# A change to a kernel

A Trainium2 kernel in raw Bass. Each change is traced through the code before it is run; then its result is given, and at the end why.

## The inputs

From the reference program:

~~~python
kernel_name = 'mk_macaron_d1_jaxref_r8_c6a4de'
~~~

The reference program's inputs, by name, type and shape:

~~~text
L0_attn_x: float32 [8, 1024, 128]
L0_attn_Wq: float32 [128, 128]
L0_attn_Wk: float32 [128, 128]
L0_attn_Wv: float32 [128, 128]
L0_attn_Wo: float32 [128, 128]
L0_attn_bo: float32 [128]
L0_ffn_Wg: float32 [8, 128, 512]
L0_ffn_Wu: float32 [8, 128, 512]
L0_ffn_Wd: float32 [8, 512, 128]
~~~

## The kernel

This version passes the check below. Parts that the changes do not touch are left out, as marked.

~~~python
from collections import defaultdict
from contextlib import ExitStack
import concourse.bass as bass
from concourse import mybir
P = 128
F32 = mybir.dt.float32
F16 = mybir.dt.float16
I32 = mybir.dt.int32
ALU = mybir.AluOpType
ACT = mybir.ActivationFunctionType
AX = mybir.AxisListType
LN_EPS = 1e-5
ATT_EPS = 1e-5
HEADS = 16
W_EXP = 4
MIN_EXP = 40
H_EXP = 2 * (7 + W_EXP + 1) - 15
# ... lines 18 to 24 stand in the diff
SPARE = 680
def macaron_program(nc, x_d, wq_d, wk_d, wv_d, wo_d, bo_d, wg_d, wu_d, wd_d, out_d):
    B, L, E = x_d.shape
    X, _, FF = wg_d.shape
    D = E // HEADS
    T = 512
    TT = T // P
    BB = L // T
    NB = B * BB
    SL = FF // P
    NC = X * SL
# ... lines 36 to 50 left out
    seg_of = {fb: s for s, fb in enumerate(segs)}
    NS = len(segs)
    NU = NS * NC
    assert B == 8 and len(seg_of) == 2 * NB
    pe_at, act_at, dve_at, pool_at, sp_at = (defaultdict(list) for _ in range(5))
    load, pair, held = defaultdict(int), {}, {}
# ... lines 57 to 66 left out
    def vector(t, kind, i, n, two=False):
        while True:
            share = room(t, n)
            if share and not (two and any(pair.get(u) == "pool" for u in share)):
                break
            t += 1
        for u, part in share.items():
            load[u] += part
            if two:
                pair[u] = "dve"
        dve_at[t].append((kind, i))
        end = max(share)
        return end + (SPARE - load[end] < 192)
    def gpsimd(t, kind, i, units):
        while any(t + k in pair for k in range(units)):
            t += 1
        pair.update({t + k: "pool" for k in range(units)})
        pool_at[t].append((kind, i))
        return t + units
    def take(t, kind, i, then=None):
        while t in held or t + 1 in held or (then and room(t + 1, T + 64) is None):
            t += 1
        held[t] = held[t + 1] = (kind, i)
        pe_at[t].append((kind, i))
        if then:
            vector(t + 1, then, i, T + 64)
        return t
    normed = {"": 0, "att_": 0}
    def layer_norm(t, i, of):
        t = vector(t, of + "stats", i, SPARE)
        t = vector(t, of + "aggr", i, SPARE // 2)
        pool_at[t].append((of + "rstd", i))
        t = max(t + 2, normed[of])
        for j in range(TT):
            act_at[t + j].append((of + "norm", TT * i + j))
        act_at[t + TT].append((of + "hi", i))
        t = gpsimd(t + TT + 1, of + "lo", i, 1)
# ... lines 104 to 110 stand in the diff
        return t + 6
    load.update({t: -(T + 64) for t in range(NC)})
    for x in range(X):
        for w, lead in (("g", -6), ("u", -5), ("d", 0)):
            t = LATE.get((w, x), max(SL * x + lead, 0))
            if x or w == "d":
                act_at[t].append(("w" + w + "_hi", x))
# ... lines 118 to 122 left out
    for t, kind, i in MAXIMA:
        dve_at[t].append((kind, i))
        load[t] += SPARE
    for t, i in SPREADS:
        held[t - 1] = held[t] = ("spread", i)
        pe_at[t].append(("spread", i))
    def blocks_of(b):
        return range(b * BB, (b + 1) * BB)
    for s, (f, blk) in enumerate(segs):
        if s:
            layer_norm(NC * s - NORM_LEAD, s, "")
        if s == 0:
            results(NU_A + LAG + 1, 0)
# ... lines 136 to 141 stand in the diff
    t = NC
# ... lines 143 to 157 stand in the diff
            act_at[t + 1].append(("q_evac", a))
            t = take(t + 3, "proj_v", a)
            act_at[t + 1].append(("v_evac", a))
        t += 2
        while (any((t + k - LAG) % NC == 0 for k in range(-4, 8))
               or any(load[t + k] for k in range(1, 4)) or any(act_at[t + k] for k in range(-2, 4))
# ... lines 164 to 169 left out
        for a in blocks_of(b):
            t = vector(t, "phi_k", a, T + 64, True)
        sp_at[t].append(("store_k", b))
        for a in blocks_of(b):
            t = vector(t, "phi_q", a, T + 64, True)
        sp_at[t].append(("store_q", b))
        begin = t
        for a in blocks_of(b):
            t = vector(t, "z_scan", a, 2 * T + 64, True)
            z = gpsimd(t, "q_z", a, 1)
        return begin, z
    def att_rounds(b, stored, t, before, rounds):
        begin = v = max(stored + 2, rounds)
        sp_at[t].append(("den_store", b))
        t = max(t + 3, before)
        sp_at[t].append(("den_load", b))
        t = vector(t + 6, "den", b, L + 64)
        act_at[t].append(("den_eps", b))
        recip = vector(t + 1, "recip", b, 7 * P)
        sp_at[recip].append(("rden_store", b))
        sp_at[recip + 2].append(("rden_load", b))
        recip += 6
        v = gpsimd(v, "k_v", b * D, 2)
        sp_at[max(v - 6, stored)] += [("k_rep", b * D), ("q_rep", b * D)]
        for r in range(b * D, (b + 1) * D):
            for j in range(BB):
                v = vector(v, "kv_scan", BB * r + j, 2 * T + 64, True)
            if (r + 1) % D:
                v = gpsimd(v, "q_state", r, 3)
                pool_at[v - 3].append(("k_v", r + 1))
                if r % D:
                    pool_at[v - 3].append(("num_add", r))
                sp_at[max(v - 9, stored)] += [("k_rep", r + 1), ("q_rep", r + 1)]
            else:
                v = gpsimd(v, "q_state", r, 2)
        pool_at[v + 1].append(("num_add", r))
# ... lines 206 to 214 stand in the diff
        if b < B:
            heads.append(att_head(b, NC + LAG + 4 + ATT_STEP * b))
        if b:
            ends = att_rounds(b - 1, *heads[b - 1], *ends)
    FIRST, LAST = -1, NU + LAG + 8
    owed = defaultdict(int)
    for t in exp_at:
        owed.update({t + k: n for k, n in OWED.items()})
    down_in, made = defaultdict(list), 0
    for t in range(LAG, LAST):
        while made < min(NU, t - LAG + 1 - owed[t]) and not (t == made + LAG and (made % NC == 0 or made == NU_A)):
            down_in[t].append(made)
# ... lines 227 to 237 stand in the diff
        wg_hi, wg_lo = sb("wg_hi", [P, NC * P], F16), sb("wg_lo", [P, NC * P], F16)
        wu_hi, wu_lo = sb("wu_hi", [P, NC * P], F16), sb("wu_lo", [P, NC * P], F16)
        wd_hi, wd_lo = sb("wd_hi", [P, NC * P], F16), sb("wd_lo", [P, NC * P], F16)
        x_tok = sb("x_tok", [P, NB * TT, E])
        n_raw = NC * P
        NR = 3
        names = [("k_act", L), ("k_lin", L), ("q_act", L), ("q_lin", L), ("v_T", 2 * L), ("rden", L), ("num", L),
                 ("k_rep", NR * L), ("q_rep", NR * L), ("kv", NR * L)]
        arena = sb("arena", [P, max(3 * n_raw, sum(n for _, n in names))])
        raw_g, raw_u, raw_d = (arena[:, i * n_raw:(i + 1) * n_raw] for i in range(3))
        part, at = {}, 0
        for name, n in names:
            part[name] = arena[:, at:at + n]
# ... lines 251 to 256 stand in the diff
        def h_sb(n):
            return arena[:, 3 * n_raw + n % NHF * T:3 * n_raw + (n % NHF + 1) * T]
        silu_sb = sb("silu_sb", [P, 3, T])
        NH = 8
        h_hi, h_lo = sb("h_hi", [P, NH, T], F16), sb("h_lo", [P, NH, T], F16)
        down_sb, turn_sb = sb("down_sb", [P, T]), sb("turn_sb", [P, T])
        Q32 = 32
# ... lines 264 to 266 left out
        xn_tok = sb("xn_tok", [P, 2, T])
        half_tok = sb("half_tok", [P, 4, 2, T], F16)
        stats = sb("stats", [P, 4, TT, 6])
        mean_var = sb("mean_var", [P, 4, TT, 2])
        var_eps, rstd = sb("var_eps", [P, 4, TT]), sb("rstd", [P, 4, TT])
        shift = sb("shift", [P, 4, TT])
        minus_half = sb("minus_half", [P, TT])
        ident, ones = sb("ident", [P, P]), sb("ones", [P, P])
# ... lines 275 to 283 stand in the diff
        amax_part = sb("amax_part", [P, 3, NP - 1])
# ... lines 285 to 295 stand in the diff
        def piece(w, i):
            return raw_of[w][:, i * n_raw // NP:(i + 1) * n_raw // NP]
        psum = [ctx.enter_context(nc.psum_tensor(f"bank{i}", [P, T], F32)) for i in range(8)]
        NG, NUP = 3, 3
# ... lines 300 to 306 stand in the diff
            if name not in sems:
                sems[name] = ctx.enter_context(nc.semaphore(name))
            return sems[name]
        x_rows = x_d.rearrange("b l e -> (b l) e")
        out_rows = out_d.rearrange("b l e -> (b l) e")
        def block_rows(rows, blk):
            return rows[blk * T:(blk + 1) * T, :].rearrange("(t p) e -> p t e", p=P)
        def x_block(blk):
            return x_tok[:, blk * TT:(blk + 1) * TT, :]
        def x_flat(blk):
            return x_block(blk).rearrange("p t e -> p (t e)")
        def cols(j, n=T):
            return slice(j * n, (j + 1) * n)
        def by_vector(w, x):
            return x == 0 and w != "d" or (w, x) in VECTOR_LOW
        def low_of(w, x):
            return sem(f"w{w}_lo" if by_vector(w, x) else f"w{w}_lo_pool")
# ... lines 324 to 327 left out
            return 16 * (r // D * (D - 1) + r % D)
        block = ctx.enter_context(nc.Block())
        @block.sync
# ... lines 331 to 336 stand in the diff
                if w < 2:
                    sp.dma_start(piece(w, i).rearrange("p (x f) -> p x f", f=FF),
                                 (wg_d, wu_d)[w][pair, :, :].rearrange("x e f -> e x f")).then_inc(sem(f"w{w}_in{i}"), 16)
                else:
                    sp.dma_start(piece(w, i).rearrange("p (c e) -> p c e", e=E),
# ... lines 342 to 344 left out
            for w in range(3):
                for i in range(1, NP):
                    load_w(w, i)
# ... lines 348 to 354 stand in the diff
                for kind, i in sp_at[n]:
                    if kind == "T":
                        sp.wait_ge(sem("lo"), i)
                        if i >= NX:
                            sp.wait_ge(sem("up"), NC * (i - NX + 1))
                        sp.dma_start_transpose(xn[:, i % NX, :, :].rearrange("p h (t q) -> p (h t) q", q=P),
                                               half_tok[:, i % 2, :, :].rearrange("p h n -> p (h n)")
                                               ).then_inc(sem(f"xn_T{i % NX}"), 16)
                    elif kind == "att_T":
                        sp.wait_ge(sem("att_lo"), i + 1)
                        if i >= BB:
                            sp.wait_ge(sem("proj_v"), i - BB + 1)
# ... lines 367 to 369 left out
                    elif kind == "store_k":
                        sp.wait_ge(sem("phi_k"), BB * (i + 1))
                        sp.dma_start(rep_d[i, 0, :, :], ka).then_inc(sem("store_k"), 16)
                    elif kind == "store_q":
                        sp.wait_ge(sem("phi_q"), BB * (i + 1))
                        sp.dma_start(rep_d[i, 1, :, :], qa).then_inc(sem("store_q"), 16)
                    elif kind == "k_rep":
                        b, d = divmod(i, D)
                        sp.wait_ge(sem("store_k"), 16 * (b + 1))
                        if i >= NR:
                            sp.wait_ge(sem("k_v"), BB * (i - NR + 1))
                        src = rep_d[b, 0, :, :].rearrange("(h d) t -> h d t", d=D)[:, d:d + 1, :]
                        sp.dma_start(ring("k_rep", i), src.to_broadcast([HEADS, D, L])).then_inc(sem(f"k_rep{i % NR}"), 16)
                    elif kind == "q_rep":
                        b, d = divmod(i, D)
                        sp.wait_ge(sem("store_q"), 16 * (b + 1))
                        if i >= NR:
                            sp.wait_ge(sem("q_state"), BB * (i - NR + 1))
                        src = rep_d[b, 1, :, :].rearrange("(h d) t -> h d t", d=D)[:, d:d + 1, :]
                        sp.dma_start(ring("q_rep", i), src.to_broadcast([HEADS, D, L])).then_inc(sem(f"q_rep{i % NR}"), 16)
                    elif kind == "den_store":
                        sp.wait_ge(sem("q_z"), BB * (i + 1))
                        sp.dma_start(term_d[i, :, :, :].rearrange("c p t -> p c t"),
                                     ql.rearrange("p (c t) -> p c t", c=D)).then_inc(sem("den_store"), 16)
# ... lines 394 to 400 stand in the diff
                        sp.wait_ge(sem("recip"), i + 1)
                        sp.dma_start(rden_d[i, :, :].rearrange("h (c t) -> c h t", c=D), den_all[:, :]
                                     ).then_inc(sem("rden_store"), 16)
                    elif kind == "rden_load":
                        sp.wait_ge(sem("rden_store"), 16 * (i + 1))
# ... lines 406 to 416 stand in the diff
                            sp.wait_ge(sem("resid"), 16 * (i + 1))
                            sp.dma_start(block_rows(out_rows, blk), x_block(blk)).then_inc(sem("out"), 16)
                        else:
                            for half in range(2):
                                sp.wait_ge(sem("resid_last"), half + 1)
                                sp.dma_start(block_rows(out_rows, blk)[:, cols(half, TT // 2), :],
                                             x_block(blk)[:, cols(half, TT // 2), :]).then_inc(sem("out"), 16)
            sp.wait_ge(sem("out"), 16 * (NB + 1))
        @block.tensor
        def _(pe):
            def take_turn(kind, i):
                before = turn[kind, i] - 1
# ... lines 429 to 431 left out
            def spread(i):
                pe.wait_ge(sem("w_diag"), i + 1)
                take_turn("spread", i)
                for j in range(SPREAD[i][1]):
                    made = pe.matmul(misc_ps[:, cols(j, P)], ones[:, :], max_diag[:, j, :], start=True, stop=True)
                made.then_inc(sem("spread"), 1)
            def norm_T():
                pe.wait_ge(sem("norm"), TT)
                for t in range(TT):
                    made = pe.transpose(down_ps[:, cols(t, P)], xn_tok[:, 0, cols(t, P)], ident[:, :])
                made.then_inc(sem("norm_T"), 1)
# ... lines 443 to 461 left out
            def up(n):
# ... lines 463 to 466 left out
                if n >= NC + NUP:
                    pe.wait_ge(sem("h_lo"), n - NUP - NC + 1)
# ... lines 469 to 475 left out
            def down(n):
                s, c = divmod(n, NC)
                i = n % NH
                pe.wait_ge(sem("h_lo"), n - NC + 1) if n >= NC else pe.wait_ge(sem("h_lo_first"), n + 1)
# ... lines 480 to 490 left out
                pe.matmul(down_ps[:, :], wd_lo[:, cols(c, P)], h_hi[:, i, :], start=False, stop=last
                          ).then_inc(sem("down"), 1)
# ... lines 493 to 510 left out
            for n in range(FIRST, LAST):
# ... lines 512 to 522 left out
                for kind, i in pe_at[n]:
                    if kind == "out_T":
                        take_turn(kind, i)
                        for t in range(TT):
                            if t % 2 == 0:
                                pe.wait_ge(sem("down_evac"), i + 1 + t // 2)
                            made = pe.transpose((misc_ps, gate_ps[0])[t // 2][:, cols(t, P)], down_sb[:, cols(t, P)], ident[:, :])
                            if t % 2:
                                made.then_inc(sem("out_T"), 1)
                    elif kind == "proj_k":
                        pe.wait_ge(sem(f"xa_T{i % BB}"), 16 * (i // BB + 1))
                        pe.wait_ge(sem("watt_lo"), 2)
                        take_turn(kind, i)
                        project(1, i % BB).then_inc(sem("proj_k"), 1)
                    elif kind == "proj_q":
                        pe.wait_ge(sem("watt_lo"), 1)
                        take_turn(kind, i)
                        project(0, i % BB).then_inc(sem("proj_q"), 1)
                    elif kind == "proj_v":
                        pe.wait_ge(sem("watt_lo"), 3)
# ... lines 543 to 555 stand in the diff
                        pe.transpose(misc_ps[:, 0:P], watt_raw[i][:, :], ident[:, :]).then_inc(sem("watt_T"), 1)
                    elif kind == "watt_spread":
                        pe.wait_ge(sem("watt_diag"), i + 1)
                        take_turn(kind, i)
                        pe.matmul(misc_ps[:, 0:P], ones[:, :], max_diag[:, 0, :], start=True, stop=True
                                  ).then_inc(sem("watt_spread"), 1)
        @block.scalar
        def _(act):
            def norm(blk, t, k, out):
                act.activation(xn_tok[:, k // 2, cols(t, P)], x_tok[:, blk * TT + t, :], ACT.Identity,
                               bias=shift[:, k, t:t + 1], scale=rstd[:, k, t:t + 1]).then_inc(sem(out), 1)
            def weight_high(w, hi, raw, of, x):
                late = int(x >= X // NP)
                act.wait_ge(sem("w_scale"), (1, 3)[late] if w != "d" else (2, 4)[late])
                act.activation(hi[:, cols(x, FF)], raw[:, cols(x, FF)], ACT.Copy, scale=scale[of[late]]
                               ).then_inc(sem(f"w{w}_hi"), 1)
# ... lines 572 to 574 left out
            def silu(n):
# ... lines 576 to 578 left out
                act.activation(silu_sb[:, n % 3, :], gate_ps[n % NG][:, :], ACT.Silu, scale=unscale[G[group(n)]]
                               ).then_inc(sem("silu"), 1)
            def high(n):
                act.wait_ge(sem("h"), n + 1)
                if n >= NH:
                    act.wait_ge(sem("down"), n - NH + 1)
                act.activation(h_hi[:, n % NH, :], up_ps[n % NUP][:, :] if n >= NC else h_sb(n), ACT.Copy).then_inc(sem("h_hi"), 1)
# ... lines 586 to 592 stand in the diff
                else:
                    for half in range(2):
                        act.activation(down_sb[:, cols(half, T // 2)], down_ps[:, cols(half, T // 2)], ACT.Copy,
                                       scale=out_scale[2]).then_inc(sem("down_evac"), 1)
# ... lines 597 to 599 left out
            for t in range(TT):
                norm(0, t, 0, "norm")
            act.wait_ge(sem("norm_T"), 1)
            act.activation(xn_hi[:, 0, :], down_ps[:, :], ACT.Copy).then_inc(sem("hi"), 1)
            weight_high("g", wg_hi, raw_g, G, 0)
            weight_high("u", wu_hi, raw_u, U, 0)
            for n in range(FIRST, LAST):
# ... lines 607 to 614 left out
                for kind, i in act_at[n]:
# ... lines 616 to 627 left out
                    elif kind == "hi":
                        act.wait_ge(sem("norm"), TT * (i + 1))
                        if i >= 3:
                            act.wait_ge(sem(f"xn_T{i % NX}"), 16 * ((i - 3) // NX + 1 if i % NX else (i - 2) // NX))
                        act.activation(half_tok[:, i % 2, 0, :], xn_tok[:, 0, :], ACT.Copy).then_inc(sem("hi"), 1)
# ... lines 633 to 639 left out
                    elif kind == "att_hi":
                        act.wait_ge(sem("att_norm"), TT * (i + 1))
                        if i >= BB:
                            act.wait_ge(sem(f"xa_T{i % BB}"), 16 * (i // BB))
                        act.activation(half_tok[:, 2 + i % 2, 0, :], xn_tok[:, 1, :], ACT.Copy).then_inc(sem("att_hi"), 1)
                    elif kind == "k_evac":
# ... lines 646 to 652 left out
                        act.activation(kl[:, cols(j)], misc_ps[:, :], ACT.Relu, scale=unscale[K]).then_inc(sem("k_evac"), 1)
                    elif kind == "q_evac":
# ... lines 655 to 659 left out
                        act.activation(qa[:, cols(j)], misc_ps[:, :], ACT.Copy, scale=unscale[Q])
                        act.activation(ql[:, cols(j)], misc_ps[:, :], ACT.Relu, scale=unscale[Q]).then_inc(sem("q_evac"), 1)
                    elif kind == "v_evac":
                        b, j = divmod(i, BB)
# ... lines 664 to 671 stand in the diff
                        act.wait_ge(sem("q_evac"), BB * (i + 1))
                        act.activation(qa[:, :], qa[:, :], ACT.Exp).then_inc(sem("exp_q"), 1)
                    elif kind == "den_eps":
                        act.wait_ge(sem("den"), i + 1)
                        act.activation(den_all[:, :], den_all[:, :], ACT.Identity, bias=att_eps).then_inc(sem("den_eps"), 1)
                    elif kind == "watt_copy":
                        act.wait_ge(sem("watt_T"), i + 1)
                        act.activation(watt_t[i][:, :], misc_ps[:, 0:P], ACT.Copy).then_inc(sem("watt_copy"), 1)
                    elif kind == "watt_hi":
                        act.wait_ge(sem("watt_scale"), i + 1)
                        act.activation(watt_hi[i][:, :], watt_t[i][:, :], ACT.Copy, scale=scale[Q + i]
                                       ).then_inc(sem("watt_hi"), 1)
        @block.vector
        def _(dve):
            def norm_stats(blk, k, out):
                for t in range(TT):
                    made = dve.bn_stats(stats[:, k, t, :], x_tok[:, blk * TT + t, :])
                made.then_inc(sem(out), 1)
            def norm_aggr(k, done, value, out):
                dve.wait_ge(sem(done), value)
                for t in range(TT):
                    made = dve.bn_aggr(mean_var[:, k, t, :], stats[:, k, t, :])
                made.then_inc(sem(out), 1)
            def piece_max(w, i, to):
                dve.wait_ge(sem(f"w{w}_in{i}"), 16)
                dve.tensor_reduce(to, piece(w, i), AX.X, ALU.max, apply_absolute_value=True).then_inc(sem("w_max"), 1)
            def diagonal(i):
                k, m = SPREAD[i]
                dve.wait_ge(sem("w_max"), (2, 3, 9, 12)[i])
                if i > 1:
                    parts = amax_part[:, 0:2, :] if m == 2 else amax_part[:, 2:3, :]
                    dve.tensor_reduce(cells(0, k, m), parts, AX.X, ALU.max).then_inc(sem("w_row"), 1)
# ... lines 704 to 706 left out
                for j in range(m):
                    made = dve.tensor_scalar(max_diag[:, j, :], ident[:, :], amax_row[k + j], None, ALU.mult)
                made.then_inc(sem("w_diag"), 1)
            def take_scale(k, m, out):
                made = dve.tensor_reduce(cells(1, k, m), misc_ps[:, 0:m * P].rearrange("p (m q) -> p m q", q=P), AX.X, ALU.max)
                made.then_inc(sem("scale_step"), 1)
                chain["scale"] += 1
                dve.wait_ge(sem("scale_step"), chain["scale"])
                for j in range(k, k + m):
                    made = dve.tensor_scalar(pow2[j].bitcast(I32), amax_all[j].bitcast(I32), EXP_MASK, None, ALU.bitwise_and)
                made.then_inc(sem("scale_step"), 1)
                chain["scale"] += 1
                dve.wait_ge(sem("scale_step"), chain["scale"])
                for j in range(k, k + m):
                    made = dve.tensor_scalar(unscale[j], pow2[j], 2.0 ** -MIN_EXP, 2.0 ** -W_EXP, ALU.max, ALU.mult)
                made.then_inc(sem("scale_step"), 1)
                chain["scale"] += 1
                dve.wait_ge(sem("scale_step"), chain["scale"])
                dve.reciprocal(cells(3, k, m), cells(4, k, m)).then_inc(sem(out), 1)
# ... lines 726 to 728 left out
            def group_scales(z):
                dve.wait_ge(sem("w_scale"), 1 + 2 * z)
                dve.tensor_scalar(h_first[z], scale[G[z]], 2.0 ** -H_EXP, None, ALU.mult)
                dve.tensor_scalar(gu_unscale[z], unscale[G[z]], unscale[U[z]], 0.5 * 2.0 ** H_EXP, ALU.mult, ALU.mult
                                  ).then_inc(sem("h_first"), 1)
            def group_out(z):
                dve.wait_ge(sem("w_scale"), 2 + 2 * z)
                dve.wait_ge(sem("h_first"), z + 1)
                dve.tensor_tensor(out_scale[z], gu_unscale[z], unscale[DN[z]], ALU.mult).then_inc(sem("out_scale"), 1)
            def weight_low(w, hi, lo, raw, of, x):
                dve.wait_ge(sem(f"w{w}_hi"), x + 1)
                dve.scalar_tensor_tensor(lo[:, cols(x, FF)], raw[:, cols(x, FF)], scale[of[x >= X // NP]], hi[:, cols(x, FF)],
                                         ALU.mult, ALU.subtract).then_inc(low_of(w, x), 1)
            def h(n):
                dve.wait_ge(sem("silu"), n + 1)
                dve.wait_ge(sem("up"), n + 1)
                if n == 0 or n == NU_A:
                    dve.wait_ge(sem("h_first"), group(n) + 1)
                elif n == NC:
                    dve.wait_ge(sem("h_scales"), 1)
                if NHF <= n < NC:
                    dve.wait_ge(sem("h_lo_first"), n - NHF + 1)
                dve.scalar_tensor_tensor(up_ps[n % NUP][:, :] if n >= NC else h_sb(n), silu_sb[:, n % 3, :], (h_scale if n >= NC else h_first)[group(n)],
                                         up_ps[n % NUP][:, :],
                                         ALU.mult, ALU.mult).then_inc(sem("h"), 1)
            def low(n):
# ... lines 755 to 760 stand in the diff
            norm_aggr(0, "stats", 1, "mean_var")
            for w in range(2):
                piece_max(w, 0, amax_row[w])
# ... lines 764 to 766 left out
            dve.tensor_tensor(xn_lo[:, 0, :], down_ps[:, :], xn_hi[:, 0, :], ALU.subtract).then_inc(sem("lo_first"), 1)
# ... lines 768 to 774 left out
            for n in range(FIRST, LAST):
# ... lines 776 to 779 left out
                for kind, i in dve_at[n]:
# ... lines 781 to 797 left out
                    elif kind == "h_scales":
                        dve.wait_ge(sem("out_scale"), 2)
                        dve.tensor_tensor(out_scale[2], out_scale[0], out_scale[1], ALU.max).then_inc(sem("out_scale"), 1)
                        dve.wait_ge(sem("out_scale"), 3)
                        dve.reciprocal(out_rec, out_scale[2]).then_inc(sem("out_rec"), 1)
                        dve.wait_ge(sem("out_rec"), 1)
                        for z in range(2):
                            made = dve.tensor_scalar(h_scale[z], out_scale[z], out_rec, h_first[z], ALU.mult, ALU.mult)
                        made.then_inc(sem("h_scales"), 1)
                    elif kind == "stats":
                        f, blk = segs[i]
# ... lines 809 to 823 stand in the diff
                            dve.wait_ge(sem("out_T"), half + 1)
                            dve.tensor_tensor(x, bank[:, cols(half, T // 2)], x, ALU.add).then_inc(sem("resid_last"), 1)
                    elif kind == "att_stats":
                        dve.wait_ge(sem("resid"), 16 * (seg_of[1, i] + 2))
# ... lines 828 to 848 left out
                    elif kind == "kv_scan":
# ... lines 850 to 855 left out
                        dve.tensor_tensor_scan(buf[:, cols(j)], buf[:, cols(j)], buf[:, cols(j)], first, ALU.add, ALU.bypass
                                               ).then_inc(sem("kv_scan"), 1)
                    elif kind == "den":
                        dve.wait_ge(sem("den_load"), 16 * (i + 1))
                        if i:
                            dve.wait_ge(sem("rden_store"), 16 * i)
                        dve.tensor_reduce(den_all[:, :], rden.rearrange("p (d t) -> p t d", d=D), AX.X, ALU.add
                                          ).then_inc(sem("den"), 1)
# ... lines 864 to 873 stand in the diff
                                          ).then_inc(sem("watt_row"), 1)
                        dve.wait_ge(sem("watt_row"), i + 1)
                        if i:
                            dve.wait_ge(sem("watt_spread"), i)
                        else:
                            dve.wait_ge(sem("spread"), 4)
                        dve.tensor_scalar(max_diag[:, 0, :], ident[:, :], amax_row[Q + i], None, ALU.mult
                                          ).then_inc(sem("watt_diag"), 1)
# ... lines 882 to 887 stand in the diff
                                                 ALU.mult, ALU.subtract).then_inc(sem("watt_lo"), 1)
        @block.gpsimd
        def _(pool):
            def row_scale(k, of, i):
                pool.wait_ge(sem(of + "mean_var"), i + 1)
                pool.tensor_scalar(var_eps[:, k, :], mean_var[:, k, :, 1], LN_EPS, None, ALU.add).then_inc(sem("pool_step"), 1)
                pool.tensor_scalar(shift[:, k, :], mean_var[:, k, :, 0], -1.0, None, ALU.mult)
# ... lines 895 to 899 left out
                pool.tensor_tensor(shift[:, k, :], shift[:, k, :], rstd[:, k, :], ALU.mult).then_inc(sem(of + "shift"), 1)
# ... lines 901 to 905 left out
            def low(n):
                pool.wait_ge(sem("h_hi"), n + 1)
                if n >= NH:
                    pool.wait_ge(sem("down"), n - NH + 1)
                pool.tensor_tensor(h_lo[:, n % NH, :], h_sb(n), h_hi[:, n % NH, :], ALU.subtract).then_inc(sem("h_lo_first"), 1)
# ... lines 911 to 919 left out
            for n in range(FIRST, LAST):
                if 0 <= n - 1 < NC:
                    low(n - 1)
                for kind, i in pool_at[n]:
                    if kind == "wg_lo":
                        weight_low("g", wg_hi, wg_lo, raw_g, i)
                    elif kind == "wu_lo":
                        weight_low("u", wu_hi, wu_lo, raw_u, i)
                    elif kind == "wd_lo":
# ... lines 929 to 935 stand in the diff
                                       ).then_inc(sem("resid"), 16)
                    elif kind == "rstd":
                        row_scale(i % 2, "", i)
                    elif kind == "att_rstd":
                        row_scale(2 + i % 2, "att_", i)
                    elif kind == "lo":
                        pool.wait_ge(sem("hi"), i + 1)
                        pool.tensor_tensor(half_tok[:, i % 2, 1, :], xn_tok[:, 0, :], half_tok[:, i % 2, 0, :], ALU.subtract
                                           ).then_inc(sem("lo"), 1)
                    elif kind == "att_lo":
# ... lines 946 to 957 stand in the diff
                        pool.wait_ge(sem("phi_q"), i + 1)
                        pool.tensor_tensor(ql[:, cols(j)], qa[:, cols(j)], kl[:, cols(j)], ALU.mult).then_inc(sem("q_z"), 1)
                    elif kind == "k_v":
                        b, d = divmod(i, D)
                        pool.wait_ge(sem(f"k_rep{i % NR}"), 16 * (i // NR + 1))
                        pool.wait_ge(sem("v_evac"), BB * (b + 1))
# ... lines 964 to 967 left out
                        for j in range(BB):
                            pool.tensor_tensor(ring("kv", i)[:, cols(j)], ring("k_rep", i)[:, cols(j)],
                                               v_T[:, cols(b % 2 * BB + j)],
                                               ALU.mult).then_inc(sem("k_v"), 1)
                    elif kind == "q_state":
                        b, d = divmod(i, D)
                        pool.wait_ge(sem(f"q_rep{i % NR}"), 16 * (i // NR + 1))
                        if d == 0 and b:
                            pool.wait_ge(sem("wo"), BB * b)
                        pool.wait_ge(sem("kv_scan"), BB * (i + 1))
                        for j in range(BB):
                            state = ring("kv", i)[:, cols(j)]
                            pool.tensor_tensor(state if d else num[:, cols(j)], ring("q_rep", i)[:, cols(j)], state, ALU.mult
                                               ).then_inc(sem("q_state"), 1)
                    elif kind == "att_out":
                        pool.wait_ge(sem("num_add"), added(i * D + D - 1))
                        pool.wait_ge(sem("rden_load"), 16 * (i + 1))
                        for j in range(BB):
                            pool.tensor_tensor(num[:, cols(j)], num[:, cols(j)], rden[:, cols(j)], ALU.mult
                                               ).then_inc(sem("att_out"), 1)
                    elif kind == "num_add":
# ... lines 989 to 991 left out
                        pool.dma_start(num, ring("kv", i), accum_op=ALU.add).then_inc(sem("num_add"), 16)
_INS = ['L0_attn_x', 'L0_attn_Wq', 'L0_attn_Wk', 'L0_attn_Wv', 'L0_attn_Wo', 'L0_attn_bo',
        'L0_ffn_Wg', 'L0_ffn_Wu', 'L0_ffn_Wd']
def kernel(**inputs):
# ... lines 996 to 1001 left out
    for name in _INS:
        a = _np.ascontiguousarray(inputs[name])
        arrays[f"in_{name}"] = a
        args.append(nc.dram_tensor(f"in_{name}", a.shape, _mybir.dt.from_np(a.dtype), kind="ExternalInput").ap())
# ... lines 1006 to 1010 left out
~~~

## The check

Each version is built for the chip and then run in the instruction-level simulator with its race detector on. The run must end, and the outputs must be finite and agree with the reference within bounds. A version can fail by a data race, a semaphore race, a deadlock, NaN or inf, wrong values, a read of memory that it has not written, or a refusal by the build. The simulator fills memory that was never written with NaN and refuses most reads of bytes that still belong to an earlier tile.

## Change 1, to the kernel above

~~~diff
--- before.py
+++ after.py
@@ -18,7 +18,7 @@
 EXP_MASK = 0x7F800000
 LAG = 4
 ATT_STEP = 102
-NORM_LEAD = 18
+NORM_LEAD = 15
 OWED = {-3: 1, -2: 2, -1: 3, 0: 4, 1: 1, 2: -1, 3: -1, 4: -1, 5: -1}
 EXP_LOAD = 800
 TURNED = 8
@@ -104,7 +104,9 @@
         sp_at[t].append((of + "T", i))
         normed[of] = t
         return t + 1
+    evacs = []
     def results(t, e):
+        evacs.append((t - 1, "down", e))
         t = vector(t, "turn", e, T + 64)
         sp_at[t].append(("turn_out", e))
         pool_at[t + 3].append(("resid", e))
@@ -136,6 +138,7 @@
         if s + 1 < NS:
             t = results(NC * (s + 1) + LAG + 1, s + 1)
         else:
+            evacs.append((NC * NS + LAG, "down", NS))
             t = take(NC * NS + LAG + 1, "out_T", NS, "resid")
         if f == 2:
             sp_at[t].append(("out", s + 1))
@@ -143,15 +146,13 @@
     for i, w in enumerate("qkvo"):
         t = take(t + 3, "watt_T", i)
         act_at[t + 1].append(("watt_copy", i))
-        if w != "o":
-            t = vector(t + 2, "watt_max", i, SPARE)
-            t = take(t + 1, "watt_spread", i, "watt_scale")
-            act_at[t + 3].append(("watt_hi", i))
-            vector(t + 4, "watt_lo", i, 256)
+        t = vector(t + 2, "watt_max", i, SPARE)
+        t = take(t + 1, "watt_spread", i, "watt_scale")
+        act_at[t + 3].append(("watt_hi", i))
+        vector(t + 4, "watt_lo", i, 256)
     def att_head(b, at):
         for j, a in enumerate(blocks_of(b)):
             t = layer_norm(max(at + 8 * j, NC * (seg_of[1, a] + 1) + LAG + TURNED), a, "att_")
-            gpsimd(t, "x_bias", a, 1)
             t = take(t + 4, "proj_k", a)
             act_at[t + 1].append(("k_evac", a))
             t = take(t + 3, "proj_q", a)
@@ -206,9 +207,21 @@
         u = v + 5
         t = max(u, recip)
         t = gpsimd(t, "att_out", b, 2)
+        act_at[t].append(("out_hi", b))
+        t = gpsimd(t + 1, "out_lo", b, 2)
         for a in blocks_of(b):
-            t = take(t + 2, "wo", a, "att_resid")
-        assert t + 2 <= NC * seg_of[2, b * BB] - NORM_LEAD
+            t += 1
+            while t in held or t + 1 in held or any((t + 1 + k - LAG) % NC == 0 for k in range(-5, 6)):
+                t += 1
+            held[t] = held[t + 1] = ("wo", a)
+            pe_at[t].append(("wo", a))
+            act_at[t + 1].append(("wo_evac", a))
+            evacs.append((t + 1, "wo", a))
+            v = vector(t + 2, "wo_turn", a, T + 64)
+            sp_at[v].append(("wo_turn_out", a))
+            pool_at[v + 2].append(("att_resid", a))
+            assert v + 5 <= NC * seg_of[2, a] - NORM_LEAD
+            t += 4
         return t, u
     exp_at, heads, ends = [], [], (0, 0)
     for b in range(B + 1):
@@ -227,11 +240,12 @@
             made += 1
     assert made == NU
     consumer = {"out_T": "resid", "proj_k": "k_evac", "proj_q": "q_evac",
-                "proj_v": "v_evac", "wo": "att_resid", "watt_T": "watt_copy",
+                "proj_v": "v_evac", "wo": "wo_evac", "watt_T": "watt_copy",
                 "watt_spread": "watt_scale", "spread": "w_scale"}
     turns = [("spread", 0)]
     turns += [held[t] for t in sorted(held) if held.get(t - 1) != held[t]]
     turn = {use: i for i, use in enumerate(turns)}
+    evac = {(kind, i): n + 1 for n, (_, kind, i) in enumerate(sorted(evacs))}
     with ExitStack() as ctx:
         def sb(name, shape, dt=F32):
             return ctx.enter_context(nc.sbuf_tensor(name, shape, dt))
@@ -251,6 +265,8 @@
             at += n
         ka, kl, qa, ql = part["k_act"], part["k_lin"], part["q_act"], part["q_lin"]
         v_T, rden, num = part["v_T"], part["rden"], part["num"]
+        out_half = rden.bitcast(F16)
+        out_hi, out_lo = out_half[:, 0:L], out_half[:, L:2 * L]
         def ring(name, i):
             return part[name][:, i % NR * L:(i % NR + 1) * L]
         NHF = 4
@@ -275,9 +291,8 @@
         max_diag = sb("max_diag", [P, 2, P])
         watt_raw = [sb(f"w{w}_raw", [P, P]) for w in "qkvo"]
         watt_t = [sb(f"w{w}_T", [P, P]) for w in "qkvo"]
-        watt_hi = [sb(f"w{w}_hi", [P, P], F16) for w in "qkv"]
-        watt_lo = [sb(f"w{w}_lo", [P, P], F16) for w in "qkv"]
-        bo_all = sb("bo_all", [P, P])
+        watt_hi = [sb(f"w{w}_hi", [P, P], F16) for w in "qkvo"]
+        watt_lo = [sb(f"w{w}_lo", [P, P], F16) for w in "qkvo"]
         den_all = sb("den_all", [P, HEADS * L // P])
         warm = sb("warm", [P, TT])
         scal = sb("scal", [P, 64])
@@ -285,11 +300,12 @@
         def col(i):
             return scal[:, i:i + 1]
         def cells(j, k, m=1):
-            return scal[:, 9 * j + k:9 * j + k + m]
-        amax_row, amax_all, pow2, scale, unscale = ([cells(j, k) for k in range(9)] for j in range(5))
-        G, U, DN, Q, K, V = (0, 2), (1, 3), (4, 5), 6, 7, 8
-        h_first, h_scale, gu_unscale = [col(45), col(46)], [col(47), col(48)], [col(49), col(50)]
-        out_scale, out_rec, att_eps = [col(51), col(52), col(53)], col(54), col(55)
+            return scal[:, 10 * j + k:10 * j + k + m]
+        amax_row, amax_all, pow2, scale, unscale = ([cells(j, k) for k in range(10)] for j in range(5))
+        G, U, DN, Q, K, V, O = (0, 2), (1, 3), (4, 5), 6, 7, 8, 9
+        h_first, h_scale, gu_unscale = [col(50), col(51)], [col(52), col(53)], [col(54), col(55)]
+        out_scale, out_rec, att_eps = [col(56), col(57), col(58)], col(59), col(60)
+        out_unscale, bo_col = col(61), col(62)
         def group(n):
             return int(n % NC >= NU_A)
         raw_of = (raw_g, raw_u, raw_d)
@@ -300,7 +316,7 @@
         gate_ps, up_ps, down_ps, misc_ps = psum[0:3], psum[3:6], psum[6], psum[7]
         rep_d = nc.dram_tensor("rep_scratch", (B, 2, P, L), F32, kind="Internal").ap()
         term_d = nc.dram_tensor("term_scratch", (B, D, P, P), F32, kind="Internal").ap()
-        turn_d = nc.dram_tensor("turn_scratch", (NS, T, E), F32, kind="Internal").ap()
+        turn_d = nc.dram_tensor("turn_scratch", (NS + NB, T, E), F32, kind="Internal").ap()
         rden_d = nc.dram_tensor("rden_scratch", (B, HEADS, L), F32, kind="Internal").ap()
         sems = {}
         def sem(name):
@@ -331,6 +347,12 @@
         def _(sp):
             def load_x(blk):
                 sp.dma_start(x_block(blk), block_rows(x_rows, blk)).then_inc(sem(f"x_in{blk}"), 16)
+            def turn_out(kind, i, to):
+                sp.wait_ge(sem("turn"), evac[kind, i])
+                for k in range(P // Q32):
+                    sp.dma_start(turn_d[to, :, cols(k, Q32)].rearrange("(s p) n -> p s n", p=Q32),
+                                 turn_sb[cols(k, Q32), :].rearrange("p (s n) -> p s n", n=Q32)
+                                 ).then_inc(sem("turn_out"), 16)
             load_x(0)
             def load_w(w, i):
                 pair = slice(i * X // NP, (i + 1) * X // NP)
@@ -348,7 +370,7 @@
             load_x(1)
             for i, src in enumerate((wq_d, wk_d, wv_d, wo_d)):
                 sp.dma_start(watt_raw[i][:, :], src).then_inc(sem(f"watt_in{i}"), 16)
-            sp.dma_start(bo_all[:, :], bo_d.rearrange("(a e) -> a e", a=1).to_broadcast([P, E])).then_inc(sem("bo_in"), 16)
+            sp.dma_start(bo_col, bo_d.rearrange("(e a) -> e a", a=1)).then_inc(sem("bo_in"), 16)
             for blk in range(2, NB):
                 load_x(blk)
             for n in range(FIRST, LAST):
@@ -394,7 +416,7 @@
                     elif kind == "den_load":
                         sp.wait_ge(sem("den_store"), 16 * (i + 1))
                         if i:
-                            sp.wait_ge(sem("att_out"), BB * i)
+                            sp.wait_ge(sem("wo"), BB * i)
                         sp.dma_start(rden, term_d[i, :, :, :].rearrange("c (h d) t -> (c h) (d t)", d=D)
                                      ).then_inc(sem("den_load"), 16)
                     elif kind == "rden_store":
@@ -406,11 +428,9 @@
                         src = rden_d[i, :, :].rearrange("h (a t) -> h a t", a=1)
                         sp.dma_start(rden, src.to_broadcast([HEADS, D, L])).then_inc(sem("rden_load"), 16)
                     elif kind == "turn_out":
-                        sp.wait_ge(sem("turn"), i + 1)
-                        for k in range(P // Q32):
-                            sp.dma_start(turn_d[i, :, cols(k, Q32)].rearrange("(s p) n -> p s n", p=Q32),
-                                         turn_sb[cols(k, Q32), :].rearrange("p (s n) -> p s n", n=Q32)
-                                         ).then_inc(sem("turn_out"), 16)
+                        turn_out("down", i, i)
+                    elif kind == "wo_turn_out":
+                        turn_out("wo", i, NS + i)
                     elif kind == "out":
                         blk = segs[i - 1][1]
                         if i < NS:
@@ -543,13 +563,14 @@
                         take_turn(kind, i)
                         project(2, i % BB).then_inc(sem("proj_v"), 1)
                     elif kind == "wo":
-                        pe.wait_ge(sem("att_out"), i + 1)
-                        pe.wait_ge(sem("watt_copy"), 4)
+                        pe.wait_ge(sem("out_lo"), i // BB + 1)
+                        pe.wait_ge(sem("watt_lo"), 4)
                         take_turn(kind, i)
-                        for t in range(TT):
-                            made = pe.matmul(misc_ps[:, cols(t, P)], num[:, cols(i % BB * TT + t, P)], watt_t[3][:, :],
-                                             start=True, stop=True)
-                        made.then_inc(sem("wo"), 1)
+                        j = cols(i % BB)
+                        pe.matmul(misc_ps[:, :], watt_hi[3][:, :], out_hi[:, j], start=True, stop=False)
+                        pe.matmul(misc_ps[:, :], watt_hi[3][:, :], out_lo[:, j], start=False, stop=False)
+                        pe.matmul(misc_ps[:, :], watt_lo[3][:, :], out_hi[:, j], start=False, stop=True
+                                  ).then_inc(sem("wo"), 1)
                     elif kind == "watt_T":
                         pe.wait_ge(sem(f"watt_in{i}"), 16)
                         take_turn(kind, i)
@@ -586,7 +607,7 @@
             def down_evac(e):
                 act.wait_ge(sem("down"), NC * e if e else NU_A)
                 if e:
-                    act.wait_ge(sem("turn"), e)
+                    act.wait_ge(sem("turn"), evac["down", e] - 1)
                 act.wait_ge(sem("out_scale"), min(e + 1, 3))
                 if e < NS:
                     act.activation(down_sb[:, :], down_ps[:, :], ACT.Copy, scale=out_scale[min(e, 2)]).then_inc(sem("down_evac"), 1)
@@ -664,8 +685,18 @@
                         act.wait_ge(sem("proj_v"), i + 1)
                         if b > 1:
                             act.wait_ge(sem("k_v"), BB * D * (b - 1))
-                        act.activation(v_T[:, cols(b % 2 * BB + j)], misc_ps[:, :], ACT.Copy, scale=unscale[V]
-                                       ).then_inc(sem("v_evac"), 1)
+                        act.activation(v_T[:, cols(b % 2 * BB + j)], misc_ps[:, :], ACT.Copy).then_inc(sem("v_evac"), 1)
+                    elif kind == "out_hi":
+                        act.wait_ge(sem("att_out"), BB * (i + 1))
+                        act.activation(out_hi, num, ACT.Copy).then_inc(sem("out_hi"), 1)
+                    elif kind == "wo_evac":
+                        act.wait_ge(sem("wo"), i + 1)
+                        act.wait_ge(sem("turn"), evac["wo", i] - 1)
+                        if i == 0:
+                            act.wait_ge(sem("bo_in"), 16)
+                            act.wait_ge(sem("out_unscale"), 1)
+                        act.activation(down_sb[:, :], misc_ps[:, :], ACT.Identity, bias=bo_col, scale=out_unscale
+                                       ).then_inc(sem("wo_evac"), 1)
                     elif kind == "exp":
                         act.wait_ge(sem("k_evac"), BB * (i + 1))
                         act.activation(ka[:, :], ka[:, :], ACT.Exp).then_inc(sem("exp_k"), 1)
@@ -755,6 +786,10 @@
                 dve.wait_ge(sem("h_hi"), n + 1)
                 dve.tensor_tensor(h_lo[:, n % NH, :], up_ps[n % NUP][:, :], h_hi[:, n % NH, :], ALU.subtract
                                   ).then_inc(sem("h_lo"), 1)
+            def turn_squares(kind, i):
+                if evac[kind, i] > 1:
+                    dve.wait_ge(sem("turn_out"), 16 * (P // Q32) * (evac[kind, i] - 1))
+                dve.transpose(turn_sb[:, :], down_sb[:, :]).then_inc(sem("turn"), 1)
             chain = {"scale": 0}
             dve.wait_ge(sem("x_in0"), 16)
             norm_stats(0, 0, "stats")
@@ -809,15 +844,16 @@
                         if f == 1:
                             dve.wait_ge(sem(f"x_in{blk}"), 16)
                         else:
-                            dve.wait_ge(sem("att_resid"), blk + 1)
+                            dve.wait_ge(sem("att_resid"), 16 * (blk + 1))
                         norm_stats(blk, i % 2, "stats")
                     elif kind == "aggr":
                         norm_aggr(i % 2, "stats", i + 1, "mean_var")
                     elif kind == "turn":
                         dve.wait_ge(sem("down_evac"), i + 1)
-                        if i:
-                            dve.wait_ge(sem("turn_out"), 16 * (P // Q32) * i)
-                        dve.transpose(turn_sb[:, :], down_sb[:, :]).then_inc(sem("turn"), 1)
+                        turn_squares("down", i)
+                    elif kind == "wo_turn":
+                        dve.wait_ge(sem("wo_evac"), i + 1)
+                        turn_squares("wo", i)
                     elif kind == "resid":
                         for half in range(2):
                             x, bank = x_flat(segs[-1][1])[:, cols(half, T // 2)], (misc_ps, gate_ps[0])[half]
@@ -864,10 +900,6 @@
                     elif kind == "recip":
                         dve.wait_ge(sem("den_eps"), i + 1)
                         dve.reciprocal(den_all[:, :], den_all[:, :]).then_inc(sem("recip"), 1)
-                    elif kind == "att_resid":
-                        dve.wait_ge(sem("wo"), i + 1)
-                        dve.wait_ge(sem("x_bias"), i + 1)
-                        dve.tensor_tensor(x_flat(i), misc_ps[:, :], x_flat(i), ALU.add).then_inc(sem("att_resid"), 1)
                     elif kind == "watt_max":
                         dve.wait_ge(sem("watt_copy"), i + 1)
                         dve.tensor_reduce(amax_row[Q + i], watt_t[i][:, :], AX.X, ALU.max, apply_absolute_value=True
@@ -882,6 +914,9 @@
                     elif kind == "watt_scale":
                         dve.wait_ge(sem("watt_spread"), i + 1)
                         take_scale(Q + i, 1, "watt_scale")
+                        if Q + i == O:
+                            dve.wait_ge(sem("watt_scale"), i + 1)
+                            dve.tensor_tensor(out_unscale, unscale[V], unscale[O], ALU.mult).then_inc(sem("out_unscale"), 1)
                     elif kind == "watt_lo":
                         dve.wait_ge(sem("watt_hi"), i + 1)
                         dve.scalar_tensor_tensor(watt_lo[i][:, :], watt_t[i][:, :], scale[Q + i], watt_hi[i][:, :],
@@ -929,7 +964,7 @@
                         weight_low("d", wd_hi, wd_lo, raw_d, i)
                     elif kind == "resid":
                         blk = segs[max(i - 1, 0)][1]
-                        pool.wait_ge(sem("turn_out"), 16 * (P // Q32) * (i + 1))
+                        pool.wait_ge(sem("turn_out"), 16 * (P // Q32) * evac["down", i])
                         if i:
                             pool.wait_ge(sem("resid"), 16 * i)
                         pool.dma_start(x_block(blk), turn_d[i, :, :].rearrange("(t p) e -> p t e", p=P), accum_op=ALU.add
@@ -946,12 +981,15 @@
                         pool.wait_ge(sem("att_hi"), i + 1)
                         pool.tensor_tensor(half_tok[:, 2 + i % 2, 1, :], xn_tok[:, 1, :], half_tok[:, 2 + i % 2, 0, :],
                                            ALU.subtract).then_inc(sem("att_lo"), 1)
-                    elif kind == "x_bias":
-                        if i == 0:
-                            pool.wait_ge(sem("bo_in"), 16)
-                        pool.wait_ge(sem("att_norm"), TT * (i + 1))
-                        bias = bo_all[:, :].rearrange("p (a e) -> p a e", a=1).to_broadcast([P, TT, E])
-                        pool.tensor_tensor(x_block(i), x_block(i), bias, ALU.add).then_inc(sem("x_bias"), 1)
+                    elif kind == "att_resid":
+                        pool.wait_ge(sem("turn_out"), 16 * (P // Q32) * evac["wo", i])
+                        pool.dma_start(x_block(i), turn_d[NS + i, :, :].rearrange("(t p) e -> p t e", p=P), accum_op=ALU.add
+                                       ).then_inc(sem("att_resid"), 16)
+                    elif kind == "out_lo":
+                        pool.wait_ge(sem("out_hi"), i + 1)
+                        for j in range(BB):
+                            made = pool.tensor_tensor(out_lo[:, cols(j)], num[:, cols(j)], out_hi[:, cols(j)], ALU.subtract)
+                        made.then_inc(sem("out_lo"), 1)
                     elif kind == "q_z":
                         j = i % BB
                         pool.wait_ge(sem("z_scan"), i + 1)
~~~

### Trace

**Step 1, the hunks in order.**
- `NORM_LEAD` goes 18 → 15. `results` logs `("down", e)` in `evacs`, and the last segment logs `("down", NS)`.
- The `watt_*` chain now also runs for "o". `x_bias` is gone.
- `att_rounds` adds `out_hi`, `out_lo`, `wo_evac`, `wo_turn`, `wo_turn_out`, and moves `att_resid` to Pool.
- `consumer["wo"]` becomes `wo_evac`, and `evac` ranks all evacuations.
- `out_hi` and `out_lo` are fp16 views of `rden`. `watt_hi/lo` gain a fourth tile and `bo_all` goes.
- `scal` uses stride 10, with new columns 50 to 62. `turn_d` grows to `NS + NB`.
- SP: `turn_out` helper, `bo_col` load, `den_load` waits on `wo`.
- PE: `wo` is three fp16 matmuls into `misc_ps`.
- ACT: new turn waits, unscaled `v_evac`, `out_hi`, `wo_evac`.
- DVE: `turn_squares`, stats wait at `16 * (blk + 1)`, `out_unscale`.
- Pool: `resid` wait by rank, DMA `att_resid`, `out_lo`.

**Step 2, shapes.** `ql` viewed `p (c t)` with c=D against `term_d` (B, D, P, P) gives L = D·128. With 16 heads and E = 128 (the `[P, P]` weights), D=8, L=1024, BB=2, NB=16. These numbers are used below.

**Step 3, `scal`.** Five rows of 10 take columns 0..49. `h_first` 50-51, `h_scale` 52-53, `gu_unscale` 54-55, `out_scale` 56-58, `out_rec` 59, `att_eps` 60, `out_unscale` 61, `bo_col` 62: all distinct and below 64. Per partition, the new fp16 pair adds 2·256 bytes and `bo_all` frees 512, so the total does not move.

**Step 4, arithmetic of `wo`.** Stationary `watt_hi[3]` is [in, out] and moving `out_hi[:, j]` is [in, 512], so `misc_ps` is [e, token], 512 fp32, one bank. The first matmul has `start=True` and the next two accumulate; the missing low·low term is negligible. V's scale stays in `v_T`, O's scale is in `watt_hi[3]`, and `out_unscale = unscale[V] * unscale[O]` removes both. The bias is per e, hence per partition, and `bo_col` is [P, 1]. Does fp16 overflow? Weights are scaled to below 32, v is a 128-term sum of normalised values, and division by the denominator makes an average: hundreds, far below 65504. The values hold.

**Step 5, `rden` reused as fp16.** `out_hi` waits `att_out >= BB*(i+1)`, so every fp32 read of `rden` has finished. `out_lo` waits `out_hi`, hence also `att_out` for `num`. The next write to `rden` is `den_load`, which waits `wo >= BB*i`; that increment sits on the last matmul of each block. The next write to `num` is `q_state` with d=0, waiting `wo >= BB*b`, and `wo` follows `out_lo`. No overlap remains.

**Step 6, turn ranks.** Does ACT and DVE program order match `evac`? Except for down 0, a down evacuation is logged at NC·(s+1)+LAG, and a `wo` one at t+1 with none of t+1-5..t+1+5 congruent to LAG. They are therefore at least 6 apart, and each `wo_turn` is requested one unit after its evacuation. `room` is left out, so the drift cannot be computed; no inversion is visible.
Values: down 0 has rank 1. Down NS has rank NS+NB+1 and waits `turn >= NS+NB`, exactly NS down turns plus 16 `wo` turns. `turn_d[NS + i]` peaks at NS+15, in bounds.

**Step 7, `turn_out` counts.** Each turn issues four DMAs, 64 counts. `turn_squares` waits 64·(rank-1) before rewriting `turn_sb`, and SP issues the next four only after `turn >= rank`. Group n+1 is never in flight while group n is incomplete, so waits at 64·rank on Pool are unambiguous.

**Step 8, removed waits.** `x_bias` carried `att_norm >= TT*(i+1)`, protecting ACT's read of `x_block(i)`. Now `att_resid` writes it after turn_out ← turn ← wo_evac ← wo ← out_lo ← the projections ← xa_T ← att_lo ← att_hi, and `att_hi` waits that same `att_norm`. The stats read precedes the norm. The data order survives. `bo_in` moves to `wo_evac` at i=0. `out_unscale` is waited there too, and itself follows `watt_scale >= 4`.

**Step 9, `att_resid` semaphore.** It was one DVE increment per block, in order. It is now a DMA:
`pool.wait_ge(sem("turn_out"), 16 * (P // Q32) * evac["wo", i])`, then `pool.dma_start(x_block(i), turn_d[NS + i...], accum_op=ALU.add).then_inc(sem("att_resid"), 16)`.
All 16 DMAs share one semaphore. The reader waits `sem("att_resid"), 16 * (blk + 1)`, so block 0 waits for 16. Can DMA 1 be in flight before DMA 0 has landed? DMA 1 needs turn_out for `wo` 1, which depends on `turn_d` writes and `turn_sb` reuse, never on `att_resid` 0. Its Pool neighbour is explicit: `resid` has `if i: pool.wait_ge(sem("resid"), 16 * i)`. `att_resid` has no such line.

**Step 10, does a queue or the stats wait order them?** The Trainium skill's DMA page says DMAs through the same engine are not ordered in completion, and that two in flight on one semaphore let a wait pass on the later one's increments. Issue order on Pool therefore does not close it.
The stats wait on DVE would close it only if stats of block 2b stood before `wo_turn` of 2b+1 in DVE order. Both blocks' `wo` are placed in one loop, a few units apart (`t += 4`, then `t += 1` and the skip), while stats of 2b lie at least 5 units after its turn, by an assert that is only a lower bound. Attention advances 102 units per batch while the segment grid is in steps of NC, so the gap cannot be minimal for all eight batches. For some pair both DMAs are outstanding when the wait for 16·(2b+1) stands. The segment order itself is left out, which leaves some doubt.
Elsewhere some overlapping DMAs have separate names: `x_in{blk}`, `xn_T{i % NX}`, `k_rep{i % NR}`.

**Step 11, the remaining turn of `misc_ps`.** `wo` is released by `wo_evac`, incremented once per block in order, matching the new consumer name. `watt_spread` 3 is released by `watt_scale` 4. The lines of `take_turn` that use this are left out.

**Step 12, weighing.** The values, aliasing and ranks close. What stands open is the shared `att_resid` semaphore: increments of block i+1 can meet the wait for block i. A data race on `x_block` would be its consequence, but the ambiguous wait is met first. The forecast is a semaphore race.

Verdict before the run: it fails with a semaphore race (chance of passing: 27 in 100).

### Result

The version deadlocked.

~~~text
DeadlockException: Deadlock detected!
simulate(): machine quiescent with 18 timeline(s) still parked — deadlock:
  Core 0: DVE waits for PL, PL waits for PE, PE waits for DVE.
  Core 0: DVE is stuck at I-22443 (TensorScalarPtr, kernel.py:892): k_v (Sem158) is 18 and must be >= 19. PL I-27644 (TensorTensor, kernel.py:1007) would add 1, but comes 5 instructions after I-27637, where PL is stuck; 109 more instructions would add to it.
  Core 0: PL is stuck at I-27637 (EventSemaphore, just before kernel.py:1018): wo (Sem161) is 1 and must be >= 2. PE I-3986 (Matmult, kernel.py:572) would add 1, but comes 9 instructions after I-3974, where PE is stuck; 14 more instructions would add to it.
  Core 0: PE is stuck at I-3974 (Matmult, kernel.py:491): h_lo (Sem188)
~~~

## Trying a fix

DVE is at a `kv_scan` needing `k_v` >= 19, at 18: row r=9. Pool adds that only after `q_state` 8 (batch 1, d=0), where it waits for `wo` >= 2, at 1. PE's second `wo` matmul group stands behind a matmul waiting on `h_lo`; the message is cut there, but DVE supplies `h_lo`, likely after that scan. The change delayed `wo` behind `out_hi`, `out_lo` and the boundary skip, while `return t, u` still starts the next rounds from `u`. `wo` now reads `out_hi` and `out_lo`, not `num`, so Pool's kept `wo` wait guards no reader. A repair must wait for the last reader of `num`, `out_lo`; delaying rounds would shift the schedule. Separately, step 9's unordered `att_resid` increments need the ordering `resid` has.

~~~diff
--- before.py
+++ after.py
@@ -984,4 +984,6 @@
                     elif kind == "att_resid":
                         pool.wait_ge(sem("turn_out"), 16 * (P // Q32) * evac["wo", i])
+                        if i:
+                            pool.wait_ge(sem("att_resid"), 16 * i)
                         pool.dma_start(x_block(i), turn_d[NS + i, :, :].rearrange("(t p) e -> p t e", p=P), accum_op=ALU.add
                                        ).then_inc(sem("att_resid"), 16)
@@ -1012,5 +1014,5 @@
                         pool.wait_ge(sem(f"q_rep{i % NR}"), 16 * (i // NR + 1))
                         if d == 0 and b:
-                            pool.wait_ge(sem("wo"), BB * b)
+                            pool.wait_ge(sem("out_lo"), b)
                         pool.wait_ge(sem("kv_scan"), BB * (i + 1))
                         for j in range(BB):
~~~

`out_lo` rises once per batch and follows `out_hi`, so count b frees `num` for batch b without PE. It stands before the next d=0 `q_state` on Pool unless `recip` comes very late. The `att_resid` wait orders every increment after those before it and needs only an issued DMA. The risk left is another cycle in a later batch, such as a delayed `wo_turn` passing a down turn, since `room` is not printed. A pass is more likely than not. Chance of passing: 77 in 100.

The patched version passed the check.

The run confirms that the ring is gone; the patched version was not run on a chip. Neither hunk was tested alone, so the `att_resid` wait is not proven necessary. "guards no reader" is false: the old wait still covered `out_lo`'s read of `num`, through PE. `att_rounds` still does not enforce that `out_lo` precedes the next d=0 `q_state` on Pool; that placement could be pinned.

## Why change 1 failed

The rule is in the code: each engine runs its list in order, so a wait must not precede work that its producer needs. Before the change the same wait was met because `wo` came straight after `att_out`, and it was needed because `wo` read `num` itself. A chip would likely hang too (not run): the Trainium skill gives VectorE and Pool strict FIFO queues and TensorE in-order matmuls.

The trace in hindsight. Step 5 quoted the fatal line, "`q_state` with d=0, waiting `wo >= BB*b`", and closed it as overlap protection. It assumed that the wait could be met where the scheduler puts it. No step laid out Pool, PE and DVE order at a batch change.

Printed code shows the danger if `att_out` starts at `u`, with units counted from `u`. `att_out` takes 0 and 1, and `out_lo` starts no earlier than 3. `wo` 0 is then at 6 or later and `wo` 1 at 11 or later, more with the eleven-residue exclusion. The next `k_v` can take 5 and 6. Its two scans of 1088 each, against a `SPARE` of 680 per unit, fill about four units from 7, and `gpsimd` skips units that a scan holds, so `q_state` is at about 11. The exclusion, or a `recip` beyond `u`, can push `wo` 1 past it. Being later is not yet a ring: it closes once `wo` 1 stands on PE behind a matmul whose `h_lo` DVE makes only after the scan of row 9. The exact units depend on `room`, left out.

Step 12's ranking was wrong: the run stopped in a deadlock. Steps 9 and 10 rightly saw that `att_resid` lacked a chaining wait; the patched version adds `pool.wait_ge(sem("att_resid"), 16 * i)`. No run shows whether that race would have been reported, and step 10's "For some pair both DMAs are outstanding" was inferred, not traced.

To carry over. When a change lengthens the chain behind an old wait in a hand-scheduled kernel, place the wait, its producer and the items queued behind each on every engine's list, and look for a ring. Also ask whether the wait still names the last reader of the buffer.
